# A change to a kernel

A Trainium2 kernel in raw Bass. Each change is traced through the code before it is run; then its result is given, and at the end why.

## The inputs

From the reference program:

~~~python
kernel_name = 'mk_adaln_d2_jaxref_r4_bd1af2'
~~~

The reference program's inputs, by name, type and shape:

~~~text
L0_attn_x: float32 [1, 4096, 256]
L0_attn_norm1_w: float32 [256]
L0_attn_Wq: float32 [256, 256]
L0_attn_Wk: float32 [256, 256]
L0_attn_Wv: float32 [256, 256]
L0_attn_beta_w: float32 [256, 1]
L0_attn_beta_b: float32 [1]
L0_attn_Wo: float32 [256, 256]
L0_attn_alpha_logit: float32 [256]
L0_attn_norm2_w: float32 [256]
L0_attn_w_gate: float32 [256, 512]
L0_attn_w_up: float32 [256, 512]
L0_attn_w_down: float32 [512, 256]
L0_ffn_router_W: float32 [2, 256, 6]
L0_ffn_router_b: float32 [2, 6]
L0_ffn_gate_bias: float32 [2, 6]
L0_ffn_exp_Wup: float32 [6, 256, 256]
L0_ffn_exp_bup: float32 [6, 256]
L0_ffn_exp_Wg: float32 [6, 256, 256]
L0_ffn_exp_bg: float32 [6, 256]
L0_ffn_exp_Wdown: float32 [6, 256, 256]
L0_ffn_exp_bdown: float32 [6, 256]
L0_ffn_share_Wup: float32 [256, 512]
L0_ffn_share_bup: float32 [512]
L0_ffn_share_Wg: float32 [256, 256]
L0_ffn_share_bg: float32 [256]
L0_ffn_share_Wdown: float32 [256, 256]
L0_ffn_share_bdown: float32 [256]
L0_ffn_norm_w: float32 [2, 256]
L0_c: float32 [1, 256]
L0_wmod: float32 [256, 1536]
L1_attn_beta: float32 [16]
L1_attn_Wq: float32 [256, 256]
L1_attn_bq: float32 [256]
L1_attn_Wk: float32 [256, 256]
L1_attn_bk: float32 [256]
L1_attn_Wv: float32 [256, 256]
L1_attn_bv: float32 [256]
L1_attn_Wo: float32 [256, 256]
L1_attn_bo: float32 [256]
L1_ffn_norm_weight: float32 [256]
L1_ffn_gate_w: float32 [8, 256]
L1_ffn_w1: float32 [8, 512, 256]
L1_ffn_b1: float32 [8, 512]
L1_ffn_w2: float32 [8, 256, 512]
L1_ffn_b2: float32 [8, 256]
L1_c: float32 [1, 256]
L1_wmod: float32 [256, 1536]
~~~

## The kernel

This version passes the check below. Parts that the changes do not touch are left out, as marked.

~~~python
import concourse.bass as bass
from concourse import mybir
from contextlib import ExitStack
F32, F32R, I32, BF16 = mybir.dt.float32, mybir.dt.float32r, mybir.dt.int32, mybir.dt.bfloat16
ALU, ACT = mybir.AluOpType, mybir.ActivationFunctionType
AX = mybir.AxisListType
P = 128
N, D = 4096, 256
KD = D // P
NT = N // P
TB = 512
NB = N // TB
CT = TB // P
HID = 2 * D
KH = HID // P
E0, NS, R0 = 6, 2, 2
U0 = NS + E0
# ... lines 18 to 38 left out
for _name, _w in (("norm_w", R0 * D), ("rb", R0 * E0), ("gb", R0 * E0), ("beta_b", 1)):
# ... lines 40 to 44 left out
NBB, NBD = blocks_of(E0), blocks_of(E1)
NQB, NQD = NBB * QB, NBD * QB
STEPS, LB, WM = 2 * NB + NBB, 2 + NBB, KD * D
# ... lines 48 to 63 left out
    def __init__(self, sem, per=1, credit=0):
        self.sem, self.per, self.credit = sem, per, credit
    def at(self, t, k=None):
        return t * self.per + (self.credit + (self.per if k is None else k))
# ... lines 68 to 71 left out
        self.sem, self.base, self.n = sem, 0, 0
    def loop(self, t, per):
        self.before, self.base, self.n, self.per = self.base + self.n, self.base + self.n + t * per, 0, per
# ... lines 75 to 88 left out
def three(pe, out, lhs, rhs, first=True, last=True):
    n, of = 0, 3 * len(lhs)
    for (lh, ll), (rh, rl) in zip(lhs, rhs):
        for a, b in ((lh, rh), (lh, rl), (ll, rh)):
            ins = pe.matmul(out, a, b, start=first and n == 0, stop=last and n == of - 1)
            n += 1
    return ins
# ... lines 96 to 127 left out
def modulation_vector(v, b, s, link, layer):
# ... lines 129 to 132 left out
    for j in (GA, GB):
# ... lines 134 to 139 left out
        last = v.scalar_tensor_tensor(b.mods[layer][:, j, :], b.gate_sign[layer][:, :], -1.0, b.mods[layer][:, j, :], ALU.add, ALU.mult)
# ... lines 141 to 166 left out
GATE_BANKS, UP_BANKS = (0, 7, 5, 6), (6, 4, 0, 7)
def a_tensor(pe, b, s):
    B = b.bank
# ... lines 170 to 180 left out
    def keys(t):
        pe.wait_ge(s.hT_hi.sem, s.hT_hi.at(t))
        pe.wait_ge(s.hT_lo.sem, s.hT_lo.at(t))
        for c in range(CT):
            three(pe, B[KEY_BANKS[c]][:, 0:WK], [h(k, c * P, P) for k in range(KD)], [W("wk", k, 0, WK) for k in range(KD)]).then_inc(s.k_ps.sem, 1)
    def values(t):
        for o in range(KD):
            three(pe, B[o][:, :], [W("wv", k, o * P, P) for k in range(KD)], [h(k) for k in range(KD)]).then_inc(s.v_ps.sem, 1)
    def queries(t):
        for o in range(KD):
            three(pe, B[4 + o][:, :], [W("wq", k, o * P, P) for k in range(KD)], [h(k) for k in range(KD)]).then_inc(s.q_ps.sem, 1)
# ... lines 192 to 221 left out
    def gate(t, o):
        three(pe, B[GATE_BANKS[o]][:, :], [W("w_gate", k, o * P, P) for k in range(KD)],
              [(b.h2T_hi[:, k, :], b.h2T_lo[:, k, :]) for k in range(KD)]).then_inc(s.gate_ps.sem, 1)
    def up(t, o):
        three(pe, B[UP_BANKS[o]][:, :], [W("w_up", k, o * P, P) for k in range(KD)],
              [(b.h2T_hi[:, k, :], b.h2T_lo[:, k, :]) for k in range(KD)]).then_inc(s.up_ps.sem, 1)
    def down(t, c):
# ... lines 229 to 231 left out
        ins = three(pe, B[4 + c // 2][:, (c % 2) * D:(c % 2 + 1) * D], [(b.mm_hi[:, k, chunk(c)], b.mm_lo[:, k, chunk(c)]) for k in range(KH)],
# ... lines 233 to 235 left out
    def early(t):
        pe.wait_ge(s.h2T_hi.sem, s.h2T_hi.at(t))
        pe.wait_ge(s.h2T_lo.sem, s.h2T_lo.at(t))
        gate(t, 0)
        up(t, 0)
    def between(t, l, second):
        if l <= 3:
            if second:
                if l == 2:
                    pe.wait_ge(s.sg.sem, s.sg.at(t, 1))
                if l == 3:
                    pe.wait_ge(s.sg.sem, s.sg.at(t, 2))
                up(t, l)
            else:
                if l == 3:
                    pe.wait_ge(s.mm_lo.sem, s.mm_lo.at(t, 1))
                gate(t, l)
        elif 2 * l - 9 + second in range(CT):
            down(t, 2 * l - 9 + second)
    def block(t, more, behind, last):
# ... lines 256 to 313 left out
        for c in range(CT):
            ins = three(pe, B[4 + c // 2][:, (c % 2) * D:(c % 2 + 1) * D], [(b.oT_hi[:, k, chunk(c)], b.oT_lo[:, k, chunk(c)]) for k in range(KD)],
# ... lines 316 to 344 left out
def a_scalar(act, b, s):
    B = b.bank
# ... lines 347 to 375 left out
    def silu(t, o):
        act.wait_ge(s.gate_ps.sem, s.gate_ps.at(t, o + 1))
        act.activation(b.sg[:, o, :], B[GATE_BANKS[o]][:, :], ACT.Silu).then_inc(s.sg.sem, 1)
# ... lines 379 to 381 left out
    def block(t, more, behind, last):
# ... lines 383 to 406 left out
        if more:
            keys(t + 1, b.sg)
# ... lines 409 to 444 left out
def a_vector(v, b, s, link):
    B = b.bank
# ... lines 447 to 488 left out
    def product(t, o):
        v.wait_ge(s.sg.sem, s.sg.at(t, o + 1))
        v.wait_ge(s.up_ps.sem, s.up_ps.at(t, o + 1))
        up = B[UP_BANKS[o]][:, :]
        v.tensor_tensor(up, up, b.sg[:, o, :], ALU.mult).then_inc(s.mm.sem, 1)
# ... lines 494 to 500 left out
    def block(t, more, behind, last):
# ... lines 502 to 534 left out
        for c in range(CT):
            v.wait_ge(s.dm_ps.sem, s.dm_ps.at(t, c + 1))
            v.wait_ge(s.m.sem, s.m.at(t, c))
            old, new = b.m[c % 2], b.m[1 - c % 2]
            v.tensor_tensor(new.rearrange("p k n -> p (k n)"), old.rearrange("p k n -> p (k n)"), B[7][:, :], ALU.add).then_inc(s.m.sem, 1)
# ... lines 540 to 642 left out
def routing_vector(v, b, s, link, kind):
    E = E1 if kind == "D" else E0
    g = b.logits[:, :, 0:E]
# ... lines 646 to 648 left out
    if kind == "D":
        v.tensor_copy(z, g).then_inc(link.sem, 1)
        v.wait_ge(link.sem, link.next())
    else:
        row = ROW["gb"] + (kind == "B1") * E0
        v.tensor_tensor(z, g, mid(b.rows[:, row:row + E0], NT), ALU.add).then_inc(link.sem, 1)
        v.wait_ge(link.sem, link.next())
    for pick, gate in ((one, ga), (two, gb)):
# ... lines 657 to 675 left out
        v.tensor_reduce(gate, t, AX.X, ALU.add).then_inc(link.sem, 1)
        v.wait_ge(link.sem, link.next())
    v.tensor_tensor(top, ga, gb, ALU.max).then_inc(link.sem, 1)
    v.wait_ge(link.sem, link.next())
    v.tensor_tensor(ga, ga, top, ALU.subtract).then_inc(link.sem, 1)
    v.wait_ge(link.sem, link.next())
    v.tensor_tensor(gb, gb, top, ALU.subtract).then_inc(s.gates[kind].sem, 1)
    v.wait_ge(s.gate_exp[kind].sem, s.gate_exp[kind].at(0))
    v.tensor_tensor(top, ga, gb, ALU.add).then_inc(link.sem, 1)
    v.wait_ge(link.sem, link.next())
    v.reciprocal(top, top).then_inc(link.sem, 1)
    v.wait_ge(link.sem, link.next())
    v.tensor_tensor(ga, ga, top, ALU.mult).then_inc(link.sem, 1)
    v.wait_ge(link.sem, link.next())
    v.tensor_tensor(gb, gb, top, ALU.mult).then_inc(link.sem, 1)
    v.wait_ge(link.sem, link.next())
def routing_scalar(act, b, s, kind):
    act.wait_ge(s.gates[kind].sem, s.gates[kind].at(0))
    act.activation(b.r_ga[:, :], b.r_ga[:, :], ACT.Exp).then_inc(s.gate_exp[kind].sem, 1)
    act.activation(b.r_gb[:, :], b.r_gb[:, :], ACT.Exp).then_inc(s.gate_exp[kind].sem, 1)
class Step:
    def __init__(self, i, kind, n, load, fresh, before):
        self.i, self.kind, self.n, self.load, self.fresh, self.before = i, kind, n, load, fresh, before
        self.dense = kind != "sort"
        self.par, self.unit, self.k = i % 2, {"new": 0, "old": 1}.get(kind), n % NBB
class Round:
    def __init__(self, rnd):
        self.rnd, self.first, self.count = rnd, rnd * STEPS, STEPS
        order = [("new", t) for t in range(NB)] + [("old", t) for t in range(NB)] + [("sort", k) for k in range(NBB)]
        self.steps, users = [], {}
        for j, (kind, n) in enumerate(order):
            load = {"new": 0, "old": 1}.get(kind, 2 + n)
            i = self.first + j
            self.steps.append(Step(i, kind, rnd * (NBB if kind == "sort" else NB) + n, rnd * LB + load, load not in users, users.get(load - 2)))
            users[load] = i
    def at(self, j):
        return self.steps[j] if 0 <= j < self.count else None
def turn_steps(rnd):
    turn = Round(rnd)
    for j in range(-1, turn.count):
        yield j, turn.at(j), turn.at(j + 1), turn.at(j + 2)
def tile_of(b, t, c=None):
    t = t % NB
    return b.x[:, t * CT * D:(t + 1) * CT * D] if c is None else b.x[:, (t * CT + c) * D:(t * CT + c + 1) * D]
def rows_of(dram, t):
    return dram[t * TB:(t + 1) * TB, :].rearrange("(c p) n -> p c n", p=P)
def by_chunk(tile):
    return tile.rearrange("p (c n) -> p c n", c=CT)
def b_bias(b, st, which, o):
    if st.dense:
        return b.bias_cols[:, st.unit, which * KD + o:which * KD + o + 1]
    return b.w_cols[st.n % 3][:, which * KD + o:which * KD + o + 1]
def b_sync(sp, b, s, r, d, dram, rnd):
    q0, t0, expert = rnd * LB, rnd * NB, {0: slice(0, 1), 1: slice(1, 2)}
# ... lines 730 to 736 stand in the diff
        if q < 2:
            sp.wait_ge(r.folded.sem, r.folded.at(q))
            sp.dma_start(b.w_raw[q][:, WM:2 * WM], b.up_turned[:, q, :]).then_inc(r.loaded[q % 2].sem, 16)
        else:
            sp.dma_start(b.w_raw[q % 2][:, WM:2 * WM], dram.folded[expert[n], :, :].squeeze(0)).then_inc(r.loaded[q % 2].sem, 16)
    def last_mat(n):
        q = q0 + n
        if q >= 2:
            sp.wait_ge(r.wd_lo.sem, r.wd_lo.at(q - 2))
        sp.dma_start(b.w_raw[q % 2][:, 2 * WM:3 * WM], d["units0"][expert[n], :, WM:2 * WM].squeeze(0)).then_inc(r.loaded_d[q % 2].sem, 16)
    def biases(n):
        kg = rnd * NBB + n - 2
        if kg >= 3:
            sp.wait_ge(r.o.sem, r.o.at(first_sort(kg - 3)))
        sp.dma_start(b.w_cols[kg % 3][:, :], dram.bias_cols[expert[n], :, :].squeeze(0)).then_inc(r.biased[kg % 3].sem, 16)
        sp.dma_start(b.w_b2[kg % 3][:, :], d["bdown0"][expert[n], :, :].squeeze(0)).then_inc(r.biased[kg % 3].sem, 16)
    for n in range(2):
        first_mats(n)
        last_mat(n)
    if rnd == 0:
        sp.wait_ge(r.folded.sem, r.folded.at(U0 - 1))
        sp.dma_start(dram.folded.rearrange("e p n -> p e n"), b.up_turned[:, :, :]).then_inc(r.fold_kept.sem, 16)
        sp.wait_ge(r.bias_folded.sem, r.bias_folded.at(0))
        sp.dma_start(dram.bias_cols.rearrange("e p n -> p e n"), b.bias_cols[:, :, :]).then_inc(r.fold_kept.sem, 16)
    if rnd == 1:
        for par in range(2):
            sp.wait_ge(r.scattered[par].sem, r.scattered[par].at((NBB - 1 - par) // 2))
        fetch_sync(sp, b, r, dram.kept[0], 0)
        fetch_sync(sp, b, r, dram.kept[0], 1)
    for t in range(NB):
        sp.wait_ge(r.h.sem, r.h.at(t0 + t))
        if t >= 2:
            sp.wait_ge(r.row_kept[t % 2].sem, r.row_kept[t % 2].at((t0 + t) // 2 - 1))
        sp.dma_start(rows_of(dram.rows[rnd], t), by_chunk(tile_of(b, t))).then_inc(r.row_kept[t % 2].sem, 16)
        if rnd == 1 and t + 2 < NB:
            fetch_sync(sp, b, r, dram.kept[0], t + 2)
    for par in range(2):
        sp.wait_ge(r.row_kept[par].sem, r.row_kept[par].at(rnd * (NB // 2) + NB // 2 - 1))
    if rnd == 0:
        sp.wait_ge(r.fold_kept.sem, r.fold_kept.at(0))
    for t in range(NB):
        if t >= 4:
            sp.wait_ge(r.gT_ps.sem, r.gT_ps.at(rnd * STEPS + NB + t - 4))
        elif rnd == 1:
            sp.wait_ge(r.ss.sem, r.ss.at(NB - 1))
        sp.dma_start(b.got[:, t % 4, :, :], rows_of(dram.rows[rnd], t)).then_inc(r.reloaded[t % 4].sem, 16)
    sp.wait_ge(r.expert.sem, r.expert.at(rnd))
    for n in range(2, LB + 1):
        if n < LB:
            first_mats(n)
        if n >= 3:
            last_mat(n - 1)
            biases(n - 1)
def first_sort(kg):
    return (kg // NBB) * STEPS + 2 * NB + kg % NBB
# ... lines 792 to 801 left out
    sp.dma_start(b.gate_raw[:, 1:, :], d["gate0"][1:].rearrange("e p n -> p e n")).then_inc(r.fold_in[1].sem, 16)
def fold_tensor(pe, b, r):
    B = b.bank
    gate = lambda u: b.gate_raw[:, max(u - NS + 1, 0), :]
    for u in range(U0):
        if u in (0, NS):
            pe.wait_ge(r.fold_in[u // NS].sem, r.fold_in[u // NS].at(0))
        if u >= len(FOLD_BANKS):
            pe.wait_ge(r.folded.sem, r.folded.at(u - len(FOLD_BANKS)))
        for o in range(KD):
            for k in range(KD):
                ins = pe.matmul(B[FOLD_BANKS[u % len(FOLD_BANKS)]][:, o * D:(o + 1) * D], b.up_turned[:, u, k * D + o * P:k * D + (o + 1) * P],
                                gate(u)[:, k * D:(k + 1) * D], start=k == 0, stop=k == KD - 1)
        ins.then_inc(r.fold_ps.sem, 1)
    pe.wait_ge(r.folded.sem, r.folded.at(FOLD_BANKS.index(FOLD_BIAS_BANK)))
    for u in range(U0):
        for o in range(KD):
            for k in range(KD):
                col = COL["bup"] + u * KD + k
                ins = pe.matmul(B[FOLD_BIAS_BANK][:, u * KD + o:u * KD + o + 1], gate(u)[:, k * D + o * P:k * D + (o + 1) * P], b.cols[:, col:col + 1], start=k == 0, stop=k == KD - 1)
    ins.then_inc(r.fold_ps.sem, 1)
    pe.wait_ge(r.folded.sem, r.folded.at(U0 - 1))
    pe.wait_ge(r.bias_folded.sem, r.bias_folded.at(0))
def fold_scalar(act, b, r):
    for u in range(U0):
        act.wait_ge(r.fold_ps.sem, r.fold_ps.at(u))
        act.activation(b.up_turned[:, u, :], b.bank[FOLD_BANKS[u % len(FOLD_BANKS)]][:, :], ACT.Copy).then_inc(r.folded.sem, 1)
def fold_vector(v, b, r):
    by_unit = lambda name: b.cols[:, COL[name]:COL[name] + U0 * KD].rearrange("p (e k) -> p e k", e=U0)
    v.wait_ge(r.fold_ps.sem, r.fold_ps.at(U0))
    v.tensor_copy(b.bias_cols[:, :, 0:KD], by_unit("bup"))
    v.tensor_tensor(b.bias_cols[:, :, KD:2 * KD], b.bank[FOLD_BIAS_BANK][:, 0:U0 * KD].rearrange("p (e k) -> p e k", e=U0), by_unit("bg"), ALU.add).then_inc(r.bias_folded.sem, 1)
def b_tensor(pe, b, s, r, rnd):
    B = b.bank
    part = lambda st, mat, k, c0, w: tuple(x[st.load % 2][:, mat * KD + k, c0:c0 + w] for x in (b.w_hi, b.w_lo))
    def turn(st):
        if st.kind == "new":
            pe.wait_ge(r.h.sem, r.h.at(st.n))
            src = lambda c, f: tile_of(b, st.n, c)[:, f * P:(f + 1) * P]
        elif st.kind == "old":
            t = st.n % NB
            pe.wait_ge(r.reloaded[t % 4].sem, r.reloaded[t % 4].at(rnd * 2 + t // 4))
            src = lambda c, f: b.got[:, t % 4, c, f * P:(f + 1) * P]
        else:
            pe.wait_ge(r.gathered[st.n % 4].sem, r.gathered[st.n % 4].at(st.n // 4))
            src = lambda c, f: b.got[:, st.n % 4, c, f * P:(f + 1) * P]
        if st.i > rnd * STEPS:
            pe.wait_ge(r.gT_lo.sem, r.gT_lo.at(st.i - 1))
            if st.kind == "new":
                pe.wait_ge(r.hT.sem, r.hT.at(st.n - 1))
        for f in range(KD):
            for c in range(QB):
                ins = pe.transpose(B[6 + f][:, c * P:(c + 1) * P], src(c, f), b.ident)
            ins.then_inc(r.gT_ps.sem, 1)
# ... lines 856 to 885 stand in the diff
            pe.wait_ge(r.wd_lo.sem, r.wd_lo.at(st.load))
        if st.i > rnd * STEPS:
            pe.wait_ge(r.o.sem, r.o.at(st.i - 1))
        for c in range(CT):
            out = B[4 + c // 2][:, (c % 2) * D:(c % 2 + 1) * D]
            ins = three(pe, out, [(b.m_hi[st.par][:, k, c * P:(c + 1) * P], b.m_lo[st.par][:, k, c * P:(c + 1) * P]) for k in range(KD)],
                        [part(st, 2, k, 0, D) for k in range(KD)], last=not st.dense)
            if st.dense:
                ins = pe.matmul(out, b.ones_r[:, :], b.bias_all[:, :], start=False, stop=True)
            if c % 2:
                ins.then_inc(r.down_ps.sem, 1)
    def counts():
        pe.wait_ge(r.picked.sem, r.picked.at(rnd))
        flat_picked = b.picked.rearrange("p e t -> p (e t)")
        pe.matmul(B[6][:, 0:E0 * NT], b.before, flat_picked, start=True, stop=True)
        pe.matmul(B[6][:, E0 * NT:2 * E0 * NT], b.every, flat_picked, start=True, stop=True).then_inc(r.counted.sem, 1)
    def inverse(j):
        pe.wait_ge(r.hot_in.sem, r.hot_in.at(4 * rnd + j))
        pe.wait_ge(r.hot_turn.sem, r.hot_turn.at(4 * rnd + j))
        pe.wait_ge(r.hot_part.sem, r.hot_part.at(4 * rnd + j))
        for col in range(COLS // 4):
            ins = pe.matmul(B[6][:, 0:2 * NQB], b.hot_in[:, col, :], b.hot_id[:, col, :, :].rearrange("p a q -> p (a q)"), start=col == 0, stop=col == COLS // 4 - 1)
        ins.then_inc(r.inverse.sem, 1)
    for j, now, after, third in turn_steps(rnd):
        if now is None:
# ... lines 911 to 917 stand in the diff
            if INVERT_AT < j <= INVERT_AT + 4:
# ... lines 919 to 925 stand in the diff
            logits(third)
        if j == COUNT_AT:
            pe.wait_ge(r.gT_lo.sem, r.gT_lo.at(third.i))
            counts()
        if INVERT_AT <= j < INVERT_AT + 4:
            pe.wait_ge(r.gT_lo.sem, r.gT_lo.at(third.i))
            inverse(j - INVERT_AT)
def b_scalar(act, b, s, r, rnd):
    B = b.bank
    def rounded(sig, done, st, lo, hi):
        loaded = r.loaded_d if lo == 2 * WM else r.loaded
        act.wait_ge(loaded[st.load % 2].sem, loaded[st.load % 2].at(st.load // 2))
        if st.before is not None:
            act.wait_ge(done.sem, done.at(st.before))
        elif st.load >= 2:
            act.wait_ge(done.sem, done.at(rnd * STEPS - 1))
        act.activation(b.w_hi_flat[st.load % 2][:, lo:hi], b.w_raw[st.load % 2][:, lo:hi], ACT.Copy).then_inc(sig.sem, 1)
    def up_weights(st):
        rounded(r.wu_hi, r.up_ps, st, 0, WM)
    def gate_weights(st):
        rounded(r.wg_hi, r.gate_ps, st, WM, 2 * WM)
    def down_weights(st):
        rounded(r.wd_hi, r.down_ps, st, 2 * WM, 3 * WM)
    def taken(st):
# ... lines 950 to 956 stand in the diff
                    act.wait_ge(r.logit_ps.sem, r.logit_ps.at(st.n - 1))
                act.activation(b.p_hT[:, f, :], B[6 + f][:, :], ACT.Copy).then_inc(r.hT.sem, 1)
    def gated(st):
        for o in range(KD):
            act.wait_ge(r.gate_ps.sem, r.gate_ps.at(st.i, o + 1))
            if o == 0 and not st.dense:
                act.wait_ge(r.biased[st.n % 3].sem, r.biased[st.n % 3].at(st.n // 3))
# ... lines 964 to 969 stand in the diff
                act.wait_ge(r.down_ps.sem, r.down_ps.at(st.i - 2))
            act.activation(b.m_hi[st.par][:, o, :], b.gs[:, o, :], ACT.Copy).then_inc(r.m_hi.sem, 1)
    def hot_part(j):
        act.wait_ge(r.hot_at.sem, r.hot_at.at(4 * rnd + j))
        act.activation(b.hot_id[:, :, 1, :], b.hot_at[:, :, :], ACT.Copy, scale=b.disp[:, DISP["p1"]]).then_inc(r.hot_part.sem, 1)
    if rnd == 1:
        weigh_scalar(act, b, r, 0, 0)
        weigh_scalar(act, b, r, 0, 1)
        square_scalar(act, b, r, 0, 0)
        weigh_scalar(act, b, r, 0, 2)
# ... lines 980 to 996 stand in the diff
            square_scalar(act, b, r, 0, j + 3)
            if j + 4 < NB:
                weigh_scalar(act, b, r, 0, j + 4)
        if j == ROUTE_AT:
            routing_scalar(act, b, s, ("B0", "B1")[rnd])
        if INVERT_AT <= j < INVERT_AT + 4:
            hot_part(j - INVERT_AT)
def back_of(b, group, t):
    return b.close_back[t % CLOSE_BUFS] if group else b.back[t % 2]
def weigh_scalar(act, b, r, group, t):
    back = back_of(b, group, t)
    if group == 0:
        act.wait_ge(r.fetched[t % 2].sem, r.fetched[t % 2].at(t // 2))
    else:
        act.wait_ge(r.closing[t].sem, r.closing[t].at(0))
    for c in range(CT):
        act.activation(back[:, 0, c, :], back[:, 0, c, :], ACT.Copy, scale=b.r_ga[:, t * CT + c:t * CT + c + 1]).then_inc(r.weighed.sem, 1)
def square_scalar(act, b, r, group, t):
    f = group * NB + t
    act.wait_ge(r.added.sem, r.added.at(f))
    if f >= 2:
        act.wait_ge(r.rs.sem, r.rs.at(NB + f - 2))
    for c in range(CT):
        act.activation(back_of(b, group, t)[:, 1, c, :], tile_of(b, t, c), ACT.Square, accum_out=b.p_ss[t % 2][:, c:c + 1]).then_inc(r.ss.sem, 1)
def mix_vector(v, b, r, group, t):
    f, back = group * NB + t, back_of(b, group, t)
    for c in range(CT):
        v.wait_ge(r.weighed.sem, r.weighed.at(f, c + 1))
        v.scalar_tensor_tensor(back[:, 0, c, :], back[:, 1, c, :], b.r_gb[:, t * CT + c:t * CT + c + 1], back[:, 0, c, :], ALU.mult, ALU.add).then_inc(r.mixed.sem, 1)
    v.wait_ge(r.mixed.sem, r.mixed.at(f))
    v.tensor_tensor(tile_of(b, t), tile_of(b, t), flat(back[:, 0, :, :]), ALU.add).then_inc(r.added.sem, 1)
def rms_gpsimd(g, b, r, group, t):
    f, par = group * NB + t, t % 2
    g.wait_ge(r.ss.sem, r.ss.at(f))
    absorb(g, b, par)
    g.tensor_scalar(b.p_rs[par][:, :], b.p_ss[par][:, :], 1.0 / D, RMS_EPS, ALU.mult, ALU.add).then_inc(r.var.sem, 1)
    g.wait_ge(r.var.sem, r.var.at(NB + f))
    g.tensor_tensor(b.p_rs[par][:, :], b.p_rs[par][:, :], b.neg_half[:, 0:CT], ALU.pow).then_inc(r.rs.sem, 1)
def b_vector(v, b, s, link, r, rnd):
    B = b.bank
    f32 = lambda ap: ap.bitcast(F32)
    def stats(t):
        par = t % 2
        for c in range(CT):
            v.bn_stats(b.p_stats[par][:, c, :], tile_of(b, t, c)).then_inc(r.stats.sem, 1)
        v.wait_ge(r.stats.sem, r.stats.at(t))
        absorb(v, b, par)
        for c in range(CT):
            v.bn_aggr(b.p_mv[par][:, c, :], b.p_stats[par][:, c, :]).then_inc(r.mv.sem, 1)
    def modulate(t):
        par = t % 2
        v.wait_ge(r.rs.sem, r.rs.at(t))
        v.wait_ge(r.x_kept[par].sem, r.x_kept[par].at(t // 2))
        for c in range(CT):
            x = tile_of(b, t, c)
            v.scalar_tensor_tensor(x, x, b.p_mv[par][:, c, 0:1], b.mods[0][:, CB, :], ALU.subtract, ALU.mult).then_inc(r.xn.sem, 1)
        for c in range(CT):
            x = tile_of(b, t, c)
            v.wait_ge(r.xn.sem, r.xn.at(t, c + 1))
            v.scalar_tensor_tensor(x, x, b.p_rs[par][:, c:c + 1], b.mods[0][:, SB, :], ALU.mult, ALU.add).then_inc(r.h.sem, 1)
    def normalise(t):
        v.wait_ge(r.rs.sem, r.rs.at(NB + t))
        for c in range(CT):
            x = tile_of(b, t, c)
            v.scalar_tensor_tensor(x, x, b.p_rs[t % 2][:, c:c + 1], b.rows[:, ROW["norm_w"]:ROW["norm_w"] + D], ALU.mult, ALU.mult).then_inc(r.h.sem, 1)
    def far(t):
        if t < NB:
            if rnd == 0:
                stats(t)
            else:
                mix_vector(v, b, r, 0, t)
    def near(t):
        if t < NB:
            if rnd == 0:
                modulate(t)
            else:
                normalise(t)
# ... lines 1074 to 1080 stand in the diff
        v.tensor_tensor(b.w_lo_flat[st.load % 2][:, a:z], b.w_raw[st.load % 2][:, a:z], f32(b.w_hi_flat[st.load % 2][:, a:z]), ALU.subtract).then_inc(lo.sem, 1)
    def up_weights(st):
        low(r.wu_hi, r.wu_lo, st, 0, WM)
    def gate_weights(st):
        low(r.wg_hi, r.wg_lo, st, WM, 2 * WM)
    def down_weights(st):
        low(r.wd_hi, r.wd_lo, st, 2 * WM, 3 * WM)
    def taken(st):
        for f in range(KD):
            v.wait_ge(r.gT_hi.sem, r.gT_hi.at(st.i, f + 1))
            if st.kind == "new":
                v.wait_ge(r.hT.sem, r.hT.at(st.n, f + 1))
            v.tensor_tensor(b.gT_lo[st.par][:, f, :], B[6 + f][:, :], f32(b.gT_hi[st.par][:, f, :]), ALU.subtract).then_inc(r.gT_lo.sem, 1)
# ... lines 1094 to 1099 stand in the diff
            v.tensor_tensor(b.m_lo[st.par][:, o, :], b.gs[:, o, :], f32(b.m_hi[st.par][:, o, :]), ALU.subtract).then_inc(r.m_lo.sem, 1)
    def send(st):
        if st.kind == "sort" and st.n >= 2:
            v.wait_ge(r.scattered[st.n % 2].sem, r.scattered[st.n % 2].at(st.n // 2 - 1))
        if st.kind == "new":
            v.wait_ge(r.row_kept[st.n % 2].sem, r.row_kept[st.n % 2].at(st.n // 2))
        for i in range(2):
            v.wait_ge(r.down_ps.sem, r.down_ps.at(st.i, i + 1))
            if st.dense:
                y = tile_of(b, st.n)[:, 2 * i * D:2 * (i + 1) * D]
                v.tensor_tensor(y, y, B[4 + i][:, :], ALU.add).then_inc(r.o.sem, 1)
            else:
                v.tensor_tensor(b.sent[st.n % 2][:, 2 * i:2 * i + 2, :], B[4 + i][:, :].rearrange("p (c n) -> p c n", c=2), mid(b.w_b2[st.n % 3], 2), ALU.add).then_inc(r.o.sem, 1)
    if rnd == 0:
        far(0)
        near(0)
        far(1)
        near(1)
        far(2)
    else:
        far(0)
        far(1)
        near(0)
        far(2)
# ... lines 1124 to 1141 stand in the diff
                down_weights(after)
        if now is not None:
            send(now)
        far(j + 4)
        near(j + 3)
        if j == ROUTE_AT:
            routing_vector(v, b, s, link, ("B0", "B1")[rnd])
            picked_vector(v, b, link, r, rnd)
        if j == COUNT_AT:
            ranks_vector(v, b, link, r, rnd)
            places_vector(v, b, link, r)
            hot_vector(v, b, r, rnd, 0)
        if INVERT_AT <= j < INVERT_AT + 4:
            inverted_vector(v, b, link, r, rnd, j - INVERT_AT)
            if j < INVERT_AT + 3:
                hot_vector(v, b, r, rnd, j - INVERT_AT + 1)
        if j == INVERT_AT + 3:
            index_vector(v, b, link, r)
def picked_vector(v, b, link, r, rnd):
    one, two = b.r_one[:, :, 0:E0], b.r_two[:, :, 0:E0]
    v.tensor_tensor(b.picked.rearrange("p e t -> p t e"), one, two, ALU.add).then_inc(r.picked.sem, 1)
def ranks_vector(v, b, link, r, rnd):
    E, nblk = E0, NBB
    table = lambda name: b.disp[:, DISP[name]]
    by_expert = lambda ap: ap.rearrange("p (e t) -> p e t", e=E)
    earlier, tile = b.bank[6][:, 0:E * NT], b.bank[6][:, E * NT:2 * E * NT]
    v.wait_ge(r.counted.sem, r.counted.at(rnd))
    v.tensor_tensor_scan(b.upto, table("reset")[:, 0:E * NT], tile, 0.0, ALU.mult, ALU.add).then_inc(link.sem, 1)
    v.wait_ge(link.sem, link.next())
    v.tensor_tensor(b.rank_of, b.upto, tile, ALU.subtract).then_inc(link.sem, 1)
    v.tensor_tensor(b.over, by_expert(b.upto)[:, :, NT - 1:NT].broadcast_to([P, E, N // BS]), mid(table("thr"), E), ALU.is_gt).then_inc(link.sem, 1)
    v.wait_ge(link.sem, link.next())
    v.tensor_tensor(b.rank_of, b.rank_of, earlier, ALU.add).then_inc(r.ranked.sem, 1)
    v.wait_ge(link.sem, link.next())
    v.tensor_reduce(b.n_blocks, b.over, AX.X, ALU.add).then_inc(link.sem, 1)
    v.wait_ge(link.sem, link.next())
    v.tensor_tensor_scan(b.last_block, b.ones[:, 0:E], b.n_blocks, 0.0, ALU.mult, ALU.add).then_inc(link.sem, 1)
    v.wait_ge(link.sem, link.next())
    v.tensor_tensor(b.first_block, b.last_block, b.n_blocks, ALU.subtract).then_inc(link.sem, 1)
    v.tensor_tensor(b.past, spread(table("blk")[:, 0:nblk], E), mid(b.last_block, nblk), ALU.is_ge).then_inc(link.sem, 1)
    v.wait_ge(link.sem, link.next())
    v.wait_ge(r.ranked.sem, r.ranked.at(rnd))
    v.scalar_tensor_tensor(by_expert(b.rank_of), spread(b.first_block, NT), float(BS), by_expert(b.rank_of), ALU.mult, ALU.add).then_inc(link.sem, 1)
    v.wait_ge(link.sem, link.next())
    v.tensor_reduce(b.expert_f, b.past, AX.X, ALU.add).then_inc(link.sem, 1)
    v.wait_ge(link.sem, link.next())
    v.wait_ge(link.sem, link.next())
    v.tensor_scalar(b.expert_i, b.expert_f, float(E - 1), float(NS), ALU.min, ALU.add).then_inc(r.expert.sem, 1)
def places_vector(v, b, link, r):
    E = E0
    one, two = b.r_one[:, :, 0:E0], b.r_two[:, :, 0:E0]
    by_expert = lambda ap: ap.rearrange("p (e t) -> p e t", e=E)
    for i, pick in enumerate((one, two)):
        v.tensor_tensor(b.where, pick.rearrange("p t e -> p e t"), by_expert(b.rank_of), ALU.mult).then_inc(link.sem, 1)
# ... lines 1196 to 1232 left out
def b_gpsimd(g, b, s, r, dram, rnd):
    def rs(t):
        par = t % 2
# ... lines 1236 to 1244 left out
    def gathers(k):
# ... lines 1246 to 1248 left out
        else:
            g.wait_ge(r.gT_ps.sem, r.gT_ps.at(rnd * STEPS + 2 * NB - 1))
# ... lines 1251 to 1291 left out
    for par in range(2):
# ... lines 1293 to 1311 left out
    B = b.bank
# ... lines 1313 to 1368 left out
        par = t % 2
# ... lines 1370 to 1399 left out
    B = b.bank
# ... lines 1401 to 1418 left out
        par = t % 2
# ... lines 1420 to 1427 left out
        par = t % 2
# ... lines 1429 to 1482 left out
    B = b.bank
# ... lines 1484 to 1564 left out
def d_prep_vector(v, b, s, r):
    def stats(t):
        par = t % 2
# ... lines 1568 to 1574 left out
        par = t % 2
# ... lines 1576 to 1586 left out
        par = t % 2
# ... lines 1588 to 1594 left out
    def logits(t):
        v.wait_ge(r.logit_ps.sem, r.logit_ps.at(t))
        v.tensor_copy(b.logits[:, t * CT:(t + 1) * CT, 0:E1], b.bank[4 + t % 2][:, 0:CT * E1].rearrange("p (c e) -> p c e", c=CT)).then_inc(r.logits.sem, 1)
    stats(0)
    for t in range(NB):
# ... lines 1600 to 1604 left out
        if t >= 2:
            logits(t - 2)
    normalise(NB - 1)
    logits(NB - 2)
    logits(NB - 1)
def d_prep_gpsimd(g, b, r):
    def rs(t):
        par = t % 2
# ... lines 1613 to 1618 left out
        par = t % 2
# ... lines 1620 to 1638 left out
def d_prep_scalar(act, b, r):
    def squares(t):
        par = t % 2
# ... lines 1642 to 1644 left out
    def take(t):
        par = t % 2
        for k in range(KD):
            act.wait_ge(r.hT_ps.sem, r.hT_ps.at(t, k + 1))
            act.activation(b.p_hT[par][:, k, :], b.bank[2 * par + k][:, :], ACT.Copy).then_inc(r.hT.sem, 1)
# ... lines 1650 to 1654 left out
def d_prep_tensor(pe, b, r):
    for t in range(NB):
        par = t % 2
        pe.wait_ge(r.hn.sem, r.hn.at(t))
        if t >= 2:
            pe.wait_ge(r.logits.sem, r.logits.at(t - 2))
# ... lines 1661 to 1665 left out
        for c in range(CT):
            for k in range(KD):
                ins = pe.matmul(b.bank[4 + par][:, c * E1:(c + 1) * E1], b.p_hT[par][:, k, c * P:(c + 1) * P], b.router["D"][:, k, :],
# ... lines 1669 to 1680 left out
    earlier, tile = b.bank[0][:, 0:E * NT], b.bank[1][:, 0:E * NT]
# ... lines 1682 to 1718 left out
    for par in range(2):
# ... lines 1720 to 1762 left out
        par = k % 3
# ... lines 1764 to 1775 left out
    for par in range(2):
# ... lines 1777 to 1787 left out
        par = k % 4
# ... lines 1789 to 1796 left out
    for par in range(2):
# ... lines 1798 to 1806 left out
def d_tensor(pe, b, r):
    B = b.bank
    w1 = lambda par, k, o: tuple(x[par][:, k * HID + o * P:k * HID + (o + 1) * P] for x in (b.w1_hi, b.w1_lo))
    w2 = lambda par, k: tuple(x[par][:, k * D:(k + 1) * D] for x in (b.w2_hi, b.w2_lo))
    def turn(k):
        par = k % 2
        pe.wait_ge(r.gathered[k % 4].sem, r.gathered[k % 4].at(k // 4))
        if k >= 1:
            pe.wait_ge(r.gT_lo.sem, r.gT_lo.at(k - 1))
# ... lines 1816 to 1819 left out
    def up(k):
        par = k % 2
        pe.wait_ge(r.gT_lo.sem, r.gT_lo.at(k))
        pe.wait_ge(r.w1_lo.sem, r.w1_lo.at(k))
        for o in range(KH):
            if k >= 1:
                pe.wait_ge(r.m_lo.sem, r.m_lo.at(k - 1, o + 1))
            three(pe, B[o][:, :], [w1(par, f, o) for f in range(KD)], [(b.gT_hi[par][:, f, :], b.gT_lo[par][:, f, :]) for f in range(KD)]).then_inc(r.up_ps.sem, 1)
    def down(k):
        par = k % 2
# ... lines 1830 to 1833 left out
        for c in range(QB):
            ins = three(pe, B[4 + c // 2][:, (c % 2) * D:(c % 2 + 1) * D],
# ... lines 1836 to 1840 left out
    up(0)
    for k in range(NBD):
        if k + 1 < NBD:
            up(k + 1)
# ... lines 1845 to 1847 left out
def d_scalar(act, b, r):
    B = b.bank
    def taken(k):
        for f in range(KD):
            act.wait_ge(r.gT_ps.sem, r.gT_ps.at(k, f + 1))
            act.activation(b.gT_hi[k % 2][:, f, :], B[6 + f][:, :], ACT.Copy).then_inc(r.gT_hi.sem, 1)
    def first(k):
        act.wait_ge(r.loaded[k % 3].sem, r.loaded[k % 3].at(k // 3))
        if k >= 2:
            act.wait_ge(r.up_ps.sem, r.up_ps.at(k - 2))
# ... lines 1858 to 1863 left out
    def hidden(k):
        def gelu(o):
            act.wait_ge(r.up_ps.sem, r.up_ps.at(k, o + 1))
# ... lines 1867 to 1878 left out
    taken(0)
    first(1)
    taken(1)
    hidden(0)
    second(0)
    for k in range(NBD):
# ... lines 1885 to 1888 left out
        if k + 2 < NBD:
            taken(k + 2)
        if k + 1 < NBD:
            second(k + 1)
def d_vector(v, b, r):
    B = b.bank
    f32 = lambda ap: ap.bitcast(F32)
    def taken(k):
        for f in range(KD):
            v.wait_ge(r.gT_hi.sem, r.gT_hi.at(k, f + 1))
            v.tensor_tensor(b.gT_lo[k % 2][:, f, :], B[6 + f][:, :], f32(b.gT_hi[k % 2][:, f, :]), ALU.subtract).then_inc(r.gT_lo.sem, 1)
# ... lines 1900 to 1916 left out
    taken(0)
    first(1)
    taken(1)
    hidden(0)
    second(0)
    for k in range(NBD):
# ... lines 1923 to 1926 left out
        if k + 2 < NBD:
            taken(k + 2)
# ... lines 1929 to 1936 left out
def d_combine_vector(v, b, r):
    for t in range(NB):
# ... lines 1939 to 1942 left out
        for c in range(CT):
            v.wait_ge(r.gated.sem, r.gated.at(t, c + 1))
            xt = b.x[:, (t * CT + c) * D:(t * CT + c + 1) * D]
            v.tensor_tensor(xt, xt, back[:, 0, c, :], ALU.add).then_inc(r.summed.sem, 1)
def d_combine_gpsimd(g, b, r):
    for t in range(NB):
        for c in range(CT):
            g.wait_ge(r.mixed.sem, r.mixed.at(t, c + 1))
            g.tensor_tensor(b.back[t % 4][:, 0, c, :], b.back[t % 4][:, 0, c, :], b.mod[:, GB, :], ALU.mult).then_inc(r.gated.sem, 1)
def program(nc, d, out):
    ctx = ExitStack()
    with ctx:
# ... lines 1955 to 1962 left out
        b.bank = [ctx.enter_context(nc.psum_tensor(f"bank{i}", [P, TB], F32)) for i in range(8)]
# ... lines 1964 to 1975 left out
        with ExitStack() as a:
# ... lines 1977 to 2002 left out
            with ExitStack() as late:
                b.h2T_hi = sb(late, "a_h2T_hi", [P, KD, TB], F32R)
                b.h2T_lo = sb(late, "a_h2T_lo", [P, KD, TB], F32R)
                b.sg = sb(late, "a_sg", [P, KH, TB])
                b.mm_hi = sb(late, "a_mm_hi", [P, KH, TB], F32R)
                b.mm_lo = sb(late, "a_mm_lo", [P, KH, TB], F32R)
        s_table = signals("", dict(load_small=80, load_x0=16, load_x=16, a_scaled=1, a_hi_done=1, set=1, alpha_e=1, h1_kept=1, stored=16, a_w=len(A_MATS), stats=CT, mv=CT, rs1=1, xn=CT, h1=CT, ss1=CT,
# ... lines 2010 to 2013 left out
                               h2T_ps=KD, h2T_hi=KD, h2T_lo=KD, gate_ps=KH, up_ps=KH, sg=KH, mm=KH, mm_hi=KH, mm_lo=KH, down_ps=2, y=(2, 1),
# ... lines 2015 to 2027 left out
        b.router = {kind: sb(after_a, "router_" + kind, [P, KD, E1 if kind == "D" else E0]) for kind in ("B0", "B1", "D")}
        b.disp = sb(after_a, "disp", [P, NDISP])
        b.before, b.every = sb(after_a, "before", [P, P], BF16), sb(after_a, "every", [P, P], BF16)
        b.logits, b.r_z, b.r_t, b.r_one, b.r_two = (sb(after_a, n, [P, NT, EP]) for n in ("logits", "r_z", "r_t", "r_one", "r_two"))
# ... lines 2032 to 2051 left out
        with ExitStack() as sc:
# ... lines 2053 to 2059 left out
            b.gT_hi, b.gT_lo = ([sb(sc, f"{n}{i}", [P, KD, BS], F32R) for i in range(2)] for n in ("gT_hi", "gT_lo"))
            b.p_hT = sb(sc, "p_hT", [P, KD, TB])
# ... lines 2062 to 2065 left out
            dispatch_buffers(sc, "b", E0, NBB)
# ... lines 2067 to 2087 left out
        with ExitStack() as sc:
# ... lines 2089 to 2093 left out
            with ExitStack() as e:
                b.p_h, b.p_xn, b.p_gh, b.p_sq = ([sb(e, f"pd_{n}{i}", [P, CT, D]) for i in range(2)] for n in ("h", "xn", "gh", "sq"))
                b.p_hT = [sb(e, f"pd_hT{i}", [P, KD, TB]) for i in range(2)]
            with ExitStack() as e:
                b.gT_hi, b.gT_lo = ([sb(e, f"d_{n}{i}", [P, KD, BS], F32R) for i in range(2)] for n in ("gT_hi", "gT_lo"))
# ... lines 2099 to 2103 left out
        a_names = ("stats", "mv", "h1", "hT_ps", "k_ps", "rk", "ema", "vtok_ps", "vtok", "kT_ps", "kT", "g_ps", "pt_ps", "aT_ps", "aT", "aTm0", "aTm", "x", "xT",
                   "ax_ps", "ax", "xax_ps", "xaxT_ps", "tT", "wT_ps", "wT", "u_ps", "u", "oT_ps", "oT_hi", "ss2", "rs3", "hn2", "h2T_ps", "h2T_hi", "h2T_lo", "gate_ps",
                   "up_ps", "sg", "mm", "mm_hi", "mm_lo", "down_ps")
        b_table = dict(stats=(CT, NB), mv=(CT, NB), var=(1, 3 * NB), rs=(1, 3 * NB), xn=(CT, 2 * NB), h=(CT, 2 * NB), gT_ps=(KD, 2 * STEPS), gT_hi=(KD, 2 * STEPS),
                       gT_lo=(KD, 2 * STEPS), hT=(KD, 2 * NB), logit_ps=(1, 2 * NB), logits=(1, 2 * NB), wu_hi=(1, 2 * LB), wu_lo=(1, 2 * LB), wg_hi=(1, 2 * LB),
                       wg_lo=(1, 2 * LB), wd_hi=(1, 2 * LB), wd_lo=(1, 2 * LB), up_ps=(KD, 2 * STEPS), folded=(1, U0), bias_folded=(1, 1), gate_ps=(KD, 2 * STEPS),
                       sg=(KD, 2 * STEPS), m=(KD, 2 * STEPS), m_hi=(KD, 2 * STEPS), m_lo=(KD, 2 * STEPS), down_ps=(2, 2 * STEPS), o=(2, 2 * STEPS),
# ... lines 2111 to 2139 left out
        s.gates = {k: signal("gates_" + k) for k in ("B0", "B1", "D")}
        s.gate_exp = {k: signal("gate_exp_" + k, 2) for k in ("B0", "B1", "D")}
        last = NB - 1
        vector_chain, gpsimd_chain = (ctx.enter_context(nc.semaphore(n)) for n in ("vector_chain", "gpsimd_chain"))
        internal = lambda name, n: nc.dram_tensor(name, (n, D), F32, kind="Internal").ap()
        dram = Names(x=internal("b_x", N), folded=nc.dram_tensor("b_folded", (U0, P, WM), F32, kind="Internal").ap(), bias_cols=nc.dram_tensor("b_bias_cols", (U0, P, 2 * KD), F32, kind="Internal").ap(),
                     rows=[internal(f"b_rows{i}", N) for i in range(R0)], kept=[internal(f"b_kept{i}", SLOT_TOP + NBB * BS) for i in range(R0)])
        def sync_b(sp):
# ... lines 2148 to 2155 left out
            for i, kind in enumerate(("B0", "B1")):
                sp.dma_start(b.router[kind][:, :, :], d["router"][i].rearrange("(k p) e -> p k e", p=P)).then_inc(s.load_b.sem, 16)
            sp.dma_start(b.router["D"][:, :, :], d["gate_w"].rearrange("(k p) e -> p k e", p=P)).then_inc(s.load_b.sem, 16)
# ... lines 2159 to 2180 left out
            v.tensor_copy(b.before, b.disp[:, DISP["before"]]).then_inc(link.sem, 1)
# ... lines 2182 to 2201 left out
        d_table = dict(stats=("stats", CT), mv=("mv", CT), var=("var", 1), rs=("rs", 1), xn=("xn", CT), h=("h", CT), ss=("ss", CT), var2=("wu_hi", 1),
                       rs2=("wu_lo", 1), hn=("weighed", CT), gh=("mixed", CT), xh=("added", CT), hT_ps=("hT", KD), hT=("folded", KD), logit_ps=("logit_ps", 1), logits=("logits", 1),
                       picked=("picked", 1), counted=("counted", 1), expert=("expert", 1), hot_at=("hot_at", 1), hot_in=("hot_in", 1), hot_turn=("hot_turn", 1),
                       hot_part=("hot_part", 1), inverse=("inverse", 1), gather_at=("gather_at", 1), scatter_at=("scatter_at", 1), gT_ps=("gT_ps", KD), gT_hi=("gT_hi", KD),
                       gT_lo=("gT_lo", KD), w1_hi=("wg_hi", 1), w1_lo=("wg_lo", 1), w2_hi=("wd_hi", 1), w2_lo=("wd_lo", 1), up_ps=("up_ps", KH), m=("m", KH), m_hi=("m_hi", KH),
                       m_lo=("m_lo", KH), down_ps=("down_ps", 2), o=("o", 2), weighed=("bias_folded", CT), mixed=("gate_ps", CT), gated=("sg", CT), summed=("x", CT))
# ... lines 2208 to 2232 left out
        def vector_d(v, link):
            v.wait_ge(rc.x.sem, rc.x.at(last))
            d_prep_vector(v, bD, s, rd)
            v.wait_ge(rd.logits.sem, rd.logits.at(last))
# ... lines 2237 to 2335 left out
def laid_out(i):
# ... lines 2337 to 2356 left out
    w["router"], w["gate_w"] = f("router_W"), i["L1_ffn_gate_w"].T
# ... lines 2358 to 2372 left out
def kernel(**inputs):
# ... lines 2374 to 2378 left out
    d = {k[3:]: nc.dram_tensor(k, v.shape, mybir.dt.from_np(v.dtype), kind="ExternalInput").ap() for k, v in arrays.items()}
    out = nc.dram_tensor("out_x", (N, D), F32, kind="ExternalOutput").ap()
# ... lines 2381 to 2383 left out
~~~

## The check

Each version is built for the chip and then run in the instruction-level simulator with its race detector on. The run must end, and the outputs must be finite and agree with the reference within bounds. A version can fail by a data race, a semaphore race, a deadlock, NaN or inf, wrong values, a read of memory that it has not written, or a refusal by the build. The simulator fills memory that was never written with NaN and refuses most reads of bytes that still belong to an earlier tile. The race detector takes semaphore waits and drains, with what follows from them, as order. Queue order serves between TensorE's matmuls and transposes, except in the row-tile case below; on another engine it does not order a compute instruction's write after an earlier compute instruction's read, whatever the distance. It also counts as data races, when nothing orders them, two engines on one PSUM bank and 32-partition quadrant, reads included; two matmuls from different row tiles of one tiling mode into one bank and quadrant; and two Pool instructions in which different Q7 cores both read or both write the same 16 partitions, the cores being counted from each operand's start partition. A wait on an engine's compute instruction covers its earlier compute instructions. Most reads of SBUF or PSUM bytes last written under another tensor's name are refused, padding included.

## Change 1, to the kernel above

~~~diff
--- before.py
+++ after.py
@@ -730,7 +730,7 @@
     def first_mats(n):
         q = q0 + n
         if q >= 2:
-            sp.wait_ge(r.wg_lo.sem, r.wg_lo.at(q - 2))
+            sp.wait_ge(r.wu_lo.sem, r.wu_lo.at(q - 2))
         if n >= 2:
             expert[n] = bass.ds(sp.value_load(b.expert_i[0:1, n - 2:n - 1], min_val=NS, max_val=U0 - 1), 1)
         sp.dma_start(b.w_raw[q % 2][:, 0:WM], d["units0"][expert[n], :, 0:WM].squeeze(0)).then_inc(r.loaded[q % 2].sem, 16)
@@ -856,30 +856,30 @@
     def logits(st):
         pe.wait_ge(r.hT.sem, r.hT.at(st.n))
         if st.i > rnd * STEPS:
-            pe.wait_ge(r.sg.sem, r.sg.at(st.i - 1))
+            pe.wait_ge(r.m.sem, r.m.at(st.i - 1, 1))
         for c in range(CT):
             for k in range(KD):
-                ins = pe.matmul(B[2][:, c * E0:(c + 1) * E0], b.p_hT[:, k, c * P:(c + 1) * P], b.router[("B0", "B1")[rnd]][:, k, :], start=k == 0, stop=k == KD - 1)
+                ins = pe.matmul(B[0][:, c * E0:(c + 1) * E0], b.p_hT[:, k, c * P:(c + 1) * P], b.router[("B0", "B1")[rnd]][:, k, :], start=k == 0, stop=k == KD - 1)
         ins.then_inc(r.logit_ps.sem, 1)
-    def up(st):
+    def gate(st):
         pe.wait_ge(r.gT_lo.sem, r.gT_lo.at(st.i))
         if st.fresh:
+            pe.wait_ge(r.wg_lo.sem, r.wg_lo.at(st.load))
+        if st.i > rnd * STEPS:
+            pe.wait_ge(r.sg.sem, r.sg.at(st.i - 1))
+        for o in range(KD):
+            three(pe, B[2 + o][:, :], [part(st, 1, k, o * P, P) for k in range(KD)],
+                  [(b.gT_hi[st.par][:, k, :], b.gT_lo[st.par][:, k, :]) for k in range(KD)]).then_inc(r.gate_ps.sem, 1)
+    def up(st):
+        if st.fresh:
             pe.wait_ge(r.wu_lo.sem, r.wu_lo.at(st.load))
+        if st.kind == "new":
+            pe.wait_ge(r.logits.sem, r.logits.at(st.n))
         for o in range(KD):
             if st.i > rnd * STEPS:
                 pe.wait_ge(r.m.sem, r.m.at(st.i - 1, o + 1))
             three(pe, B[o][:, :], [part(st, 0, k, o * P, P) for k in range(KD)],
                   [(b.gT_hi[st.par][:, k, :], b.gT_lo[st.par][:, k, :]) for k in range(KD)]).then_inc(r.up_ps.sem, 1)
-    def gate(st):
-        if st.fresh:
-            pe.wait_ge(r.wg_lo.sem, r.wg_lo.at(st.load))
-        if st.kind == "new":
-            pe.wait_ge(r.logits.sem, r.logits.at(st.n))
-        if st.i > rnd * STEPS:
-            pe.wait_ge(r.sg.sem, r.sg.at(st.i - 1))
-        for o in range(KD):
-            three(pe, B[2 + o][:, :], [part(st, 1, k, o * P, P) for k in range(KD)],
-                  [(b.gT_hi[st.par][:, k, :], b.gT_lo[st.par][:, k, :]) for k in range(KD)]).then_inc(r.gate_ps.sem, 1)
     def down(st):
         pe.wait_ge(r.m_lo.sem, r.m_lo.at(st.i))
         if st.fresh:
@@ -911,7 +911,7 @@
             turn(after)
             logits(after)
         if after is not None:
-            up(after)
+            gate(after)
         if third is not None:
             if j == COUNT_AT + 1:
                 pe.wait_ge(r.ranked.sem, r.ranked.at(rnd))
@@ -919,7 +919,7 @@
                 pe.wait_ge(r.inverted.sem, r.inverted.at(4 * rnd + j - INVERT_AT - 1))
             turn(third)
         if after is not None:
-            gate(after)
+            up(after)
         if now is not None:
             down(now)
         if third is not None and third.kind == "new":
@@ -950,7 +950,7 @@
         for f in range(KD):
             act.wait_ge(r.gT_ps.sem, r.gT_ps.at(st.i, f + 1))
             if f == 0 and st.i - 2 >= rnd * STEPS:
-                act.wait_ge(r.gate_ps.sem, r.gate_ps.at(st.i - 2))
+                act.wait_ge(r.up_ps.sem, r.up_ps.at(st.i - 2))
             act.activation(b.gT_hi[st.par][:, f, :], B[6 + f][:, :], ACT.Copy).then_inc(r.gT_hi.sem, 1)
             if st.kind == "new":
                 if st.n >= 1:
@@ -964,6 +964,7 @@
             if st.i > rnd * STEPS:
                 act.wait_ge(r.m_lo.sem, r.m_lo.at(st.i - 1, o + 1))
             act.activation(b.gs[:, o, :], B[2 + o][:, :], ACT.Silu, bias=b_bias(b, st, 1, o)).then_inc(r.sg.sem, 1)
+    def rounded_product(st):
         for o in range(KD):
             act.wait_ge(r.m.sem, r.m.at(st.i, o + 1))
             if o == 0 and st.i - 2 >= rnd * STEPS:
@@ -980,17 +981,19 @@
         square_scalar(act, b, r, 0, 1)
     for j, now, after, third in turn_steps(rnd):
         if now is None:
+            gate_weights(after)
+            taken(after)
             up_weights(after)
-            taken(after)
-            gate_weights(after)
+        if third is not None and third.fresh:
+            gate_weights(third)
+        if after is not None:
+            gated(after)
         if third is not None:
+            taken(third)
             if third.fresh:
                 up_weights(third)
-            taken(third)
-            if third.fresh:
-                gate_weights(third)
         if after is not None:
-            gated(after)
+            rounded_product(after)
             if after.fresh:
                 down_weights(after)
         if rnd == 1 and j + 3 < NB:
@@ -1074,7 +1077,7 @@
     def logits(st):
         v.wait_ge(r.logit_ps.sem, r.logit_ps.at(st.n))
         t, row = st.n % NB, ROW["rb"] + rnd * E0
-        v.tensor_tensor(b.logits[:, t * CT:(t + 1) * CT, 0:E0], B[2][:, 0:CT * E0].rearrange("p (c e) -> p c e", c=CT),
+        v.tensor_tensor(b.logits[:, t * CT:(t + 1) * CT, 0:E0], B[0][:, 0:CT * E0].rearrange("p (c e) -> p c e", c=CT),
                         mid(b.rows[:, row:row + E0], CT), ALU.add).then_inc(r.logits.sem, 1)
     def low(hi, lo, st, a, z):
         v.wait_ge(hi.sem, hi.at(st.load))
@@ -1094,6 +1097,7 @@
     def gated(st):
         for o in range(KD):
             v.wait_ge(r.sg.sem, r.sg.at(st.i, o + 1))
+            v.wait_ge(r.up_ps.sem, r.up_ps.at(st.i, o + 1))
             v.scalar_tensor_tensor(b.gs[:, o, :], B[o][:, :], b_bias(b, st, 0, o), b.gs[:, o, :], ALU.add, ALU.mult).then_inc(r.m.sem, 1)
         for o in range(KD):
             v.wait_ge(r.m_hi.sem, r.m_hi.at(st.i, o + 1))
@@ -1124,18 +1128,18 @@
         near(1)
     for j, now, after, third in turn_steps(rnd):
         if now is None:
+            gate_weights(after)
+            taken(after)
             up_weights(after)
-            taken(after)
-            gate_weights(after)
             logits(after)
         elif after is not None and after.kind == "new":
             logits(after)
         if third is not None:
             if third.fresh:
-                up_weights(third)
+                gate_weights(third)
             taken(third)
             if third.fresh:
-                gate_weights(third)
+                up_weights(third)
         if after is not None:
             gated(after)
             if after.fresh:
~~~

### Trace

Step 1, the hunks in order.
- `first_mats`: the wait before refilling `w_raw[q % 2][:, 0:2*WM]` moves from `wg_lo` to `wu_lo`.
- PE: `logits` moves from bank 2 to bank 0 and waits `m.at(i-1, 1)` instead of `sg`. `gate` (banks 2, 3) takes over the `gT_lo` wait and loses the `logits` wait. `up` (banks 0, 1) gains the `logits` wait.
- PE loop: `gate(after)`, `turn(third)`, `up(after)`, `down(now)`, `logits(third)`.
- Scalar `taken`: the release of `gT_hi[par]` moves to `up_ps(i-2)`.
- Scalar: `gated` is split, with `rounded_product` separate.
- Scalar loop: `gate_weights(third)`, `gated(after)`, `taken(third)`, `up_weights(third)`, `rounded_product(after)`, `down_weights(after)`.
- Vector: `logits` reads `B[0]`. `gated` gains an `up_ps` wait. The weight calls are swapped.

Step 2, `w_raw` reuse. Does `wu_lo(q-2)` cover the gate half? Vector runs `gate_weights`, `taken`, `up_weights`, both at j=-1 and for a fresh third, so `wg_lo` comes earlier in the same queue, and a wait on an engine's compute instruction covers its earlier compute instructions. Scalar's reads: `low` begins with `v.wait_ge(hi.sem, hi.at(st.load))`, and `wu_hi` follows `wg_hi` on Scalar. Both halves are free.

Step 3, does the sync queue starve? NB=8, so steps 0-7 are new (load 0), 8-15 old (load 1), and step 14+n uses load n. `first_mats(4)` waits `wu_lo(2)`, made when step 16 is third, j=14. Load 4 is wanted by `gate_weights(18)` at j=16. Behind it, `last_mat(3)` waits `wd_lo(1)`, made at j=7, and `biases(3)` serves step 17, gated at j=16. In general `first_mats(n)` is released in j=10+n and needed at j=12+n. `biases(n-1)` waits on `o` of step 10+n, sent at j=10+n, and is wanted at 12+n. No cycle here. In round 1, q-2 = LB-2 and LB-1 are loads finished in round 0.

Step 4, weight tiles. `rounded` waits `done.at(st.before)`. For third = step 18, before = 16 = now at j=16, and `gate_ps(16)` and `up_ps(16)` both come from PE's iteration 15. Steps 8 and 16 have no user or users already past. For the first load of round 1, `before` is None and the `rnd * STEPS - 1` branch applies. PE reads the gate part only in `gate` and the up part only in `up`, so each counter guards its own columns, low copies included, since Vector writes those after `hi`.

Step 5, the cold start, j=-1, round 0.
- PE: `turn(0)`, `logits(0)`, `gate(0)`, `turn(1)`, `up(0)`, `logits(1)`.
- Scalar: `gate_weights(0)`, `taken(0)`, `up_weights(0)`, `gated(0)`, `taken(1)`, `rounded_product(0)`, `down_weights(0)`.
- Vector: `gate_weights(0)`, `taken(0)`, `up_weights(0)`, `logits(0)`, `taken(1)`, `gated(0)`.

Scalar's `gated(0)` needs `gate_ps(0)`; PE needs `gT_lo(0)` and `wg_lo(0)`, both reached by Vector without `up_ps`. Then `turn(1)` needs `gT_lo(0)`, `hT(0)` and `h(1)`; Vector has `near(1)` before the loop. `up(0)` needs `wu_lo(0)` and `logits(0)`; Vector's `logits(0)` needs only `logit_ps(0)`. Vector's `taken(1)` waits `gT_hi(1)`, which follows Scalar's `gated(0)`, already free. `m(0)` then lets PE's `logits(1)` go. Everything advances.

Step 6, a middle trip, j=3: now 3, after 4, third 5. `gate(4)`: `gT_lo(4)` and `sg(3)` are from trip 2. Scalar `gated(4)`: `gate_ps(4)`, `m_lo(3)`, ready. `turn(5)`: `gT_lo(4)`, `hT(4)`, and `h(5)` from `near(5)` in trip 2. `up(4)`: `m(3, o+1)`, and `logits(4)` at the head of Vector's trip 3, fed by PE's `logits(4)` at the tail of trip 2. Scalar `taken(5)`: `up_ps(3)`, `logit_ps(4)`, both earlier. `down(3)` needs `m_lo(3)`, `o(2)`. `logits(5)` needs `hT(5)` and `m(4, 1)`, which Vector issues before its `m_hi` wait. No mutual wait.

Step 7, the count and inverse trips. `turn(third)` at j=COUNT_AT+1 waits `ranked`, and later ones wait `inverted`. Vector reaches those helpers after `gated(after)`, which needs `up_ps(after)`; PE issues that `up` before `counts()` or `inverse()` of the same trip. `hot_part` follows Scalar's `rounded_product(after)`, which needs only `m`. The only work newly placed before the blocked turn is `gate`, touching banks 2 and 3, not bank 6. The index helpers' interiors are partly left out, but their place in the loops is unchanged.

Step 8, bank 0, where the new sharing sits. Its sequence is: `up(i-1)` o=0 writes, Vector reads and posts `m(i-1)` count 1, PE `logits(i)` writes, Vector `logits(i)` reads, PE `up(i)` writes. First edge: `pe.wait_ge(r.up`-side is the new `v.wait_ge(r.up_ps.sem, r.up_ps.at(st.i, o + 1))`. Second: `r.m.at(st.i - 1, 1)`; the o=0 operation is the first `m` increment of a step, and only it reads bank 0. Last: `r.logits.at(st.n)`. While Vector reads bank 0, PE may be in banks 2, 3, 6, 7 or 1. Each logits group of KD=2 matmuls finishes before the next starts in other columns, so clearing bits over the bank harms no open sum, by the Trainium skill's PSUM page.

Step 9, the unguarded first step. With `st.i == rnd * STEPS`, `logits` skips the `m` wait. In round 1, PE's preceding `down(STEPS-1)` waited `m_lo`, which follows `m` on Vector. In round 0, `turn(0)` waits Vector's `h(0)`, `hT(0)` is Scalar's, and `fold_tensor` ends on `folded` and `bias_folded`. Earlier readers on both engines therefore precede the write.

Step 10, banks 2 and 3. Scalar's Silu reads are released to `gate(i)` by the full `sg(i-1)`. For the first step of round 1, the same `m_lo` passes through `sg`. Vector no longer reads them.

Step 11, activations. `gT_hi/lo[par]`: `up` is now the later PE reader, and matmuls complete in program order by the Trainium skill's tensor engine page, so `up_ps(i-2)` covers `gate` too. For round 1's first two steps, Scalar has passed `rounded_product` of step STEPS-1, through `m`, through `up_ps`. `gs`: the Silu overwrite waits `m_lo(i-1, o+1)`, itself after `m_hi`; for round 1's first step, `gate_ps` implies `gT_lo` from Vector beyond the last `m_lo`. `m_hi[par]` still waits `down_ps(i-2)`. `up` lacks a `gT_lo` wait, yet `gate(after)` took it earlier on PE.

Step 12, operands and last trips. Vector's product has one PSUM input, `B[o]`, the other in SBUF, unchanged. At j=STEPS-2 third is None, and `gate`, `up`, `gated`, `rounded_product` still run. At STEPS-1 only `down` and `send` run. Increment totals per semaphore are unchanged, so later offsets hold.

Step 13, weighing. No place stayed open. The riskiest new access is the logits matmul into bank 0 while Vector may still be consuming the previous up product; `pe.wait_ge(r.m.sem, r.m.at(st.i - 1, 1))` closes it, with `r.logits.at(st.n)` in `up` on the other side. The products themselves are the same, so values should hold. The forecast is a pass.

Verdict before the run: it passes the check (chance of passing: 93 in 100).

### Result

The version passed the check. It also gave the right result on a Trainium2 chip.

## Why change 1 passed

A near version failed with a data race:

~~~text
PsumBankConflict: PSUM bank conflict (core 0): DVE READ(bank0) and the earlier PE WRITE(bank0) both use PSUM bank 0, partitions 0-31, and nothing orders them: the earlier instruction is PE instruction #2838 and engine DVE is only synchronized with PE instructions through #2832.
Prior Instruction I-14140 :  PE Matmult out=[dt.float32@bank0_set:[[512, 128], [1, 512]]] in=[dt.float32r@gT_hi0_set+512:[[1024, 128], [1, 512]], dt.float32r@w_lo0_set+256:[[1536, 128], [1, 128]]] start_tensor_calc=False stop_tensor_calc=True tile_size=(128, 128) tile_position=(0, 0)  update:S[xT]++1
[cut]
~~~

From that version to this one:

~~~diff
--- before.py
+++ after.py
@@ -1098,4 +1098,5 @@
         for o in range(KD):
             v.wait_ge(r.sg.sem, r.sg.at(st.i, o + 1))
+            v.wait_ge(r.up_ps.sem, r.up_ps.at(st.i, o + 1))
             v.scalar_tensor_tensor(b.gs[:, o, :], B[o][:, :], b_bias(b, st, 0, o), b.gs[:, o, :], ALU.add, ALU.mult).then_inc(r.m.sem, 1)
         for o in range(KD):
~~~

The easiest place to break is Vector's product in `gated`, which reads `B[o]`. `up(after)` now follows `gate(after)` and `turn(third)` on TensorE. In the old order `up` came first, so `sg`, raised by Silu after `gate_ps`, also implied that `up` had finished, since a wait on an engine's compute instruction covers its earlier compute instructions. After the swap `sg` proves only `gate`. The added `v.wait_ge(r.up_ps.sem, r.up_ps.at(st.i, o + 1))` restores the edge.

The near version lacks only that line. Its message reports DVE reading bank 0 against PE #2838, with DVE synchronized through #2832. The PE operands, `w_lo0_set+256` with `gT_hi0_set+512` and `stop_tensor_calc=True`, fit the sixth and last matmul of `up` with o=0. The difference of six equals one `three` call over KD=2. The DVE instruction is not printed, but Vector's other reader of bank 0 in these loops, `logits`, waits `logit_ps`, whose matmuls come after the earlier `up`. That leaves the product, the instruction the added line guards. The deciding rule is the check's on one bank and quadrant; the Trainium skill's PSUM page also calls such an overlap a hardware error.

Bank 0's new user, `logits`, is held by `r.m.at(st.i - 1, 1)` before it and `r.logits.at(st.n)` before `up` overwrites it. In the first step of round 1, the preceding `down` waited `m_lo`, which follows those products on Vector.

The trace in hindsight. The forecast was right. Step 8 decided it: it set out bank 0's sequence and named the `up_ps`, `m` and `logits` waits. Step 13 ranked the logits matmul as the riskiest access, while the near run shows the product's missing `up_ps` wait failing.

Step 8 is false in "PE may be in banks 2, 3, 6, 7 or 1": `down(now)` writes `B[4 + c // 2]`, so banks 4 and 5 belong there. Its fragment `pe.wait_ge(r.up` stands nowhere in the code. Neither changes the result, since banks 4 and 5 are not bank 0. Step 7 is false in saying that `rounded_product(after)` "needs only `m`": it also waits `r.down_ps.at(st.i - 2)`, as step 11 says. That `down` is issued in the trip before, so no cycle follows.

Step 7 leaned on helper interiors partly left out, step 9 on an unprinted `FOLD_BANKS`. The simulator pass settles for this build the deadlock doubts of steps 3, 5, 6 and 7.

To carry over. When two TensorE stages swap order, check every consumer that waited only on the later stage's chain: it loses its implied order against the other stage and needs that order restored, for example by a wait on that stage's own semaphore, before reading its PSUM bank.
